# A change to a kernel

A Trainium2 kernel in raw Bass. Each change is traced through the code before it is run; then its result is given, and at the end why.

## The inputs

From the reference program:

~~~python
kernel_name = 'mk_cond_resid_d1_seqx_r4_8c6c49'
_drawn_inputs = setup_inputs
def setup_inputs(seed: int=0):
    np.random.seed(seed)
    _w = jnp.asarray
    def _rec_inputs():
        import jax
        import jax.numpy as jnp
        _rk = jax.random.key(seed)
        x = -0.0002928 + 1 * jax.random.normal(jax.random.fold_in(_rk, 1), (64, 64, 256), jnp.float32)
        _lenS = 64 - jax.random.randint(jax.random.fold_in(_rk, 7), (64,), 0, max(1, 64 // 4) + 1, jnp.int32)
        _lenS2 = 64 - jax.random.randint(jax.random.fold_in(_rk, 8), (64,), 0, max(1, 64 // 4) + 1, jnp.int32)
        cond_256 = -0.106481 + 1.03144 * jax.random.normal(jax.random.fold_in(_rk, 11), (64, 64), jnp.float32)
        return (x, cond_256)
    x, cond_256 = _rec_inputs()
    def _L0_cond_setup():
        import jax, jax.numpy as jnp
        import numpy as np
        TOP_K = 2
        EPS = 1e-06
        B, S, H, G, E, M = (2, 512, 256, 64, 8, 512)
        key = jax.random.key(seed)
        ks = jax.random.split(key, 16)
        s_h = 1.0 / np.sqrt(H)
        s_g = 1.0 / np.sqrt(G)
        s_m = 1.0 / np.sqrt(M)
        return {'x': jax.random.normal(ks[0], (B, S, H), jnp.float32), 'genre_embed': jax.random.normal(ks[1], (B, 1, G), jnp.float32), 'rms_w': jnp.ones((H,), jnp.float32), 'wg_W': jax.random.normal(ks[2], (H, E), jnp.float32) * s_h, 'wg_b': jnp.zeros((E,), jnp.float32), 'gg_W': jax.random.normal(ks[3], (G, E), jnp.float32) * s_g, 'gg_b': jnp.zeros((E,), jnp.float32), 'W1': jax.random.normal(ks[4], (E, H, M), jnp.float32) * s_h, 'b1': jnp.zeros((E, M), jnp.float32), 'W2': jax.random.normal(ks[5], (E, M, M), jnp.float32) * s_m, 'b2': jnp.zeros((E, M), jnp.float32), 'W3': jax.random.normal(ks[6], (E, M, H), jnp.float32) * s_m, 'b3': jnp.zeros((E, H), jnp.float32)}
    _L0_cond_all = _L0_cond_setup()
    _L0_cond_in = {k: v for k, v in _L0_cond_all.items() if k in ('rms_w', 'wg_W', 'wg_b', 'gg_W', 'gg_b', 'W1', 'b1', 'W2', 'b2', 'W3', 'b3')}
    del _L0_cond_all
    return {'x': x, 'cond_256': cond_256, 'L0_cond_rms_w': _L0_cond_in['rms_w'], 'L0_cond_wg_W': _L0_cond_in['wg_W'], 'L0_cond_wg_b': _L0_cond_in['wg_b'], 'L0_cond_gg_W': _L0_cond_in['gg_W'], 'L0_cond_gg_b': _L0_cond_in['gg_b'], 'L0_cond_W1': _L0_cond_in['W1'], 'L0_cond_b1': _L0_cond_in['b1'], 'L0_cond_W2': _L0_cond_in['W2'], 'L0_cond_b2': _L0_cond_in['b2'], 'L0_cond_W3': _L0_cond_in['W3'], 'L0_cond_b3': _L0_cond_in['b3']}
def setup_inputs(seed=0):
    import zlib
    import numpy as np
    out = dict(_drawn_inputs(seed))
    spreads = {'L0_cond_rms_w': (1.0, 0.2),
     'L0_cond_wg_b': (0.0, 0.1),
     'L0_cond_gg_b': (0.0, 0.1),
     'L0_cond_b1': (0.0, 0.32),
     'L0_cond_b2': (0.0, 0.1),
     'L0_cond_b3': (0.0, 0.1)}
    factors = {}
    for name, (base, spread) in spreads.items():
        noise = np.random.default_rng([zlib.crc32(name.encode()), seed]).standard_normal(out[name].shape)
        drawn = base * np.exp(spread * noise) if base else spread * noise
        out[name] = jnp.asarray(drawn.astype(out[name].dtype))
    for name, factor in factors.items():
        out[name] = (out[name] * factor).astype(out[name].dtype)
    return out
~~~

## The kernel

This version passes the check below. Parts that the changes do not touch are left out, as marked.

~~~python
from contextlib import ExitStack
import concourse.bass as bass
from concourse import mybir
ALU = mybir.AluOpType
ACT = mybir.ActivationFunctionType
AX = mybir.AxisListType
RED = bass.bass_isa.ReduceOp
F32 = mybir.dt.float32
F16 = mybir.dt.float16
I32 = mybir.dt.int32
U32 = mybir.dt.uint32
P = 128
E = 8
H = 256
M = 512
N = 4096
J = N // P
G = 64
KH = H // P
KM = M // P
T = 256
SUB = T // P
TILES = (2 * N - E) // T + E
COLS = TILES * SUB
MAXT = N // T
RING = 3
GROUPS = TILES // RING
assert TILES % RING == 0
CHUNK = 2048
CHUNKS = 2 * E
WE = 2 * CHUNK
W1_AT, W3_AT, W2_AT = 0, KH * M, KH * M + KM * H
STAGES = 3
PRM = 12 + H
TOP_LOG = 15
WSCALE = float(2.0 ** 14)
EPS = 1e-6
# ... lines 38 to 50 stand in the diff
    with ExitStack() as ctx:
        def sb(name, shape, dt):
            return ctx.enter_context(nc.sbuf_tensor(name, shape, dt))
        def sem(name):
            return ctx.enter_context(nc.semaphore(name))
        w_hi = sb("w_hi", [P, E * WE], F16)
        w_lo = sb("w_lo", [P, E * WE], F16)
        stage = sb("stage", [P, STAGES, CHUNK], F32)
        prm = sb("prm", [P, E, PRM], F32)
        area = sb("area", [P, J * H], F32)
        ident = sb("ident", [P, P], F32)
        tab_from = sb("tab_from", [P, COLS], I32)
        tab_to = sb("tab_to", [P, COLS], I32)
        tab_w = sb("tab_w", [P, COLS], F32)
        etile = sb("etile", [P, TILES], I32)
        cfrom = sb("cfrom", [P, RING, SUB], I32)
# ... lines 67 to 73 stand in the diff
        packed = sb("packed", [P, KH + KH * E + 2 * E * KM], F32)
        rmsw = packed[:, 0:KH]
        wg_in = packed[:, KH:KH + KH * E].rearrange("p (k e) -> p k e", k=KH)
        bias_in = packed[:, KH + KH * E:].rearrange("p (e c) -> p e c", e=E)
        wgs = sb("wgs", [P, KH, E], F32)
        cond_g = sb("cond_g", [G + 2, P + E], F32)
        cond_s, ggw_s = cond_g[:, 0:P], cond_g[:, P:P + E]
        sel_f = sb("sel_f", [P, 64], F32)
        ssq = sb("ssq", [P, J], F32)
        var = sb("var", [P, J], F32)[:, :]
        rstd = sb("rstd", [P, J], F32)[:, :]
        wsq = sb("wsq", [P, CHUNKS, 2], F32)
        fsq = sb("fsq", [P, CHUNKS, 2], F32)
        fpow = sb("fpow", [P, CHUNKS, 2], F32)
        expo = sb("expo", [P, E, 5], I32)
        scale = sb("scale", [P, E, 5], F32)
        inv_scale = sb("inv_scale", [P, E, 5], F32)
# ... lines 91 to 96 stand in the diff
        k_tile = sb("k_tile", [P, MAXT], F32)
        i_tile = sb("i_tile", [P, TILES], F32)
        part, whole = small[:, 0, :], small[:, 1, :]
        xmax, xmax_all = small[:, 2, 0:1], small[:, 3, 0:1]
# ... lines 101 to 107 stand in the diff
            return area[:, at[0] - cols:at[0]]
        h1_32, h2_32 = take(KM * T), take(KM * T)
        h1_hi, h1_lo, h2_hi, h2_lo = (take(KM * T // 2).bitcast(F16) for _ in range(4))
        xg = take(RING * SUB * H).rearrange("p (s u h) -> p s u h", s=RING, u=SUB)
        xt_hi, xt_lo = (take(KH * T // 2).bitcast(F16) for _ in range(2))
        y32 = take(SUB * H)
        yb = take(RING * SUB * H).rearrange("p (s u h) -> p s u h", s=RING, u=SUB)
# ... lines 115 to 121 stand in the diff
        cmp_n = take(E * MAXT)
# ... lines 123 to 130 stand in the diff
        wt = take(2 * J)
        wt_h = take(2 * J)
# ... lines 133 to 139 stand in the diff
        assert at[0] <= J * H
        def chunk_scale(q, a):
            which = 2 if q % 2 else a
            return scale[:, q // 2, which:which + 1]
# ... lines 144 to 149 stand in the diff
            return ap.rearrange("p (e j) -> p j e", e=E)
        def over_j(ap):
# ... lines 152 to 160 stand in the diff
        s_const = sem("s_const")
        s_cid = sem("s_cid")
        s_small = sem("s_small")
        s_x = [sem(f"s_x{c}") for c in range(4)]
        s_w = [sem(f"s_w{c}") for c in range(STAGES)]
        s_out0 = sem("s_out0")
        s_b3 = sem("s_b3")
# ... lines 168 to 174 stand in the diff
        s_wsq = sem("s_wsq")
        s_pool = sem("s_pool")
        s_wsc = sem("s_wsc")
        s_whi = sem("s_whi")
        s_low_p = sem("s_low_p")
        s_low_v = sem("s_low_v")
        s_dve = sem("s_dve")
        s_diff = sem("s_diff")
        s_exp = sem("s_exp")
        s_sel = sem("s_sel")
        s_cnt = sem("s_cnt")
        s_hot = sem("s_hot")
# ... lines 187 to 192 stand in the diff
        s_prm = sem("s_prm")
        s_cw = sem("s_cw")
        s_xg = [sem(f"s_xg{s}") for s in range(RING)]
# ... lines 196 to 204 left out
        s_h2h = sem("s_h2h")
        s_h2 = sem("s_h2")
        s_l3 = sem("s_l3")
# ... lines 208 to 223 stand in the diff
            sp.dma_start(packed[:, :], small_in).then_inc(s_small, 16)
            for c in range(4):
                js = J // 4
                sp.dma_start(area[:, c * js * H:(c + 1) * js * H],
                             x.rearrange("(p j) h -> p (j h)", p=P)[:, c * js * H:(c + 1) * js * H])\
                  .then_inc(s_x[c], 16)
            for q in range(CHUNKS):
# ... lines 231 to 233 left out
                if q == STAGES - 1:
                    sp.dma_start(prm[:, :, 12:PRM], b3.unsqueeze(0).to_broadcast([P, E, H])).then_inc(s_b3, 16)
                if q == EARLY + STAGES - 1:
                    sp.dma_start(out, x).then_inc(s_out0, 16)
        @block.gpsimd
        def _(pool):
            chain = [0]
            def link(ins):
                chain[0] += 1
                ins.then_inc(s_pool, 1)
                pool.wait_ge(s_pool, chain[0])
            link(pool.memset(ident[:, :], 0.0))
            pool.affine_select(out=ident[:, :], in_=ident[:, :], compare_op=ALU.not_equal, fill=1.0,
# ... lines 247 to 254 stand in the diff
            pool.iota(iota_c[:, :], pattern=[[1, COLS]], base=0, channel_multiplier=0,
                      allow_small_or_imprecise_dtypes=True).then_inc(s_const, 1)
            pool.iota(rank[:, :], pattern=[[-1, E]], base=E, channel_multiplier=0,
                      allow_small_or_imprecise_dtypes=True).then_inc(s_const, 1)
            def power_of_two(to, exponent, value):
                link(pool.tensor_scalar(exponent, value.bitcast(I32), 2.0 ** -MANT, BIAS + 50.0, ALU.mult, ALU.min))
                return pool.tensor_scalar(to.bitcast(I32), exponent, float(TOP_LOG), 2.0 ** MANT, ALU.add, ALU.mult)
            def inverse(to, exponent):
                return pool.tensor_scalar(to.bitcast(I32), exponent, -2.0 ** MANT,
                                          (2.0 * BIAS - TOP_LOG) * 2.0 ** MANT, ALU.mult, ALU.add)
            def weight_scales(q):
                e, to, w = q // 2, 2 * (q % 2), 2 - q % 2
                pool.wait_ge(s_wsq, 2 * q + 2)
                link(pool.partition_all_reduce(fsq[:, q, :], wsq[:, q, :], P, RED.add))
                if q % 2:
                    link(pool.tensor_tensor(fsq[:, q, 0:1], fsq[:, q, 0:1], fsq[:, q, 1:2], ALU.add))
                link(pool.tensor_tensor(fpow[:, q, 0:w], fsq[:, q, 0:w], halves[:, 0:w], ALU.pow))
                power_of_two(scale[:, e, to:to + w], expo[:, e, to:to + w], fpow[:, q, 0:w]).then_inc(s_wsc, 1)
            pool.iota(tokv[:, :], pattern=[[1, J]], base=-N // 2, channel_multiplier=J,
                      allow_small_or_imprecise_dtypes=True).then_inc(s_const, 1)
            pool.iota(k_tile[:, :], pattern=[[T, MAXT]], base=0, channel_multiplier=0,
                      allow_small_or_imprecise_dtypes=True).then_inc(s_const, 1)
            pool.iota(i_tile[:, :], pattern=[[1, TILES]], base=0, channel_multiplier=0,
                      allow_small_or_imprecise_dtypes=True).then_inc(s_const, 1)
            def parameters(first, n):
                es = slice(first, first + n)
                one, two = bound[:, es, 0], bound[:, es, 1]
                w1_sq, w2_sq = fsq[:, 2 * first:2 * (first + n):2, 0], fsq[:, 2 * first + 1:2 * (first + n):2, 0]
                link(pool.tensor_scalar(one, w1_sq, xmax4, None, ALU.mult))
                link(pool.tensor_tensor(one, one, whole[:, es], ALU.add))
                link(pool.tensor_tensor(two, one, w2_sq, ALU.mult))
                link(pool.tensor_tensor(two, two, whole[:, E + first:E + first + n], ALU.add))
                link(pool.tensor_tensor(bpow[:, es, :].rearrange("p e c -> p (e c)"),
                                        bound[:, es, :].rearrange("p e c -> p (e c)"), halves[:, 0:2 * n], ALU.pow))
                link(power_of_two(scale[:, es, 3:5], expo[:, es, 3:5], bpow[:, es, :]))
                link(inverse(inv_scale[:, es, :], expo[:, es, :]))
                c1, c2, c3 = (prm[:, es, c] for c in range(3))
                s1, s3, s2, sh1, sh2 = (scale[:, es, c] for c in range(5))
                inv_s1, inv_s3, inv_s2, inv_sh1, inv_sh2 = (inv_scale[:, es, c] for c in range(5))
                pool.tensor_scalar(c1, sh1, inv_sx, None, ALU.mult)
                pool.tensor_tensor(c2, sh2, inv_sh1, ALU.mult)
                pool.tensor_tensor(c3, inv_sh2, inv_s3, ALU.mult)
                for at, sh in ((4, sh1), (8, sh2)):
                    bias = prm[:, es, at:at + 4]
                    link(pool.tensor_tensor(bias, bias, sh.unsqueeze(2).to_broadcast([P, n, 4]), ALU.mult))
                pool.tensor_tensor(c1, c1, inv_s1, ALU.mult)
                return pool.tensor_tensor(c2, c2, inv_s2, ALU.mult)
            def low_parts(q):
                for a in range(2):
                    if by_gpsimd(q, a):
                        at_w = q * CHUNK + a * HALF
                        pool.wait_ge(s_whi, 2 * q + a + 1)
                        pool.tensor_tensor(w_lo[:, at_w:at_w + HALF], stage[:, q % STAGES, a * HALF:(a + 1) * HALF],
                                           w_hi[:, at_w:at_w + HALF], ALU.subtract).then_inc(s_low_p, 1)
            for c in range(4):
                pool.wait_ge(s_var, c + 1)
                js = slice(c * J // 4, (c + 1) * J // 4)
                pool.tensor_tensor(rstd[:, js], var[:, js], halves[:, js], ALU.pow).then_inc(s_pow, 1)
            for q in range(EARLY):
                weight_scales(q)
                if q == 0:
                    pool.wait_ge(s_norm, 1)
                    link(pool.partition_all_reduce(xmax_all, xmax, P, RED.max))
                    link(pool.partition_all_reduce(whole, part, P, RED.add))
                    link(pool.tensor_tensor(xpow, xmax_all, halves[:, 0:1], ALU.pow))
                    link(pool.tensor_scalar(xmax4, xmax_all, 4.0, None, ALU.mult))
# ... lines 321 to 332 stand in the diff
                pool.wait_ge(s_idx, copied)
                pool.sem_inc(s_own, 1)
                for u in range(SUB):
# ... lines 336 to 339 left out
            def copy_parameters(i, s):
                e = pool.value_load(etile[0:1, bass.ds(i, 1)], min_val=0, max_val=E - 1)
                pool.tensor_copy(cprm[:, s, :], prm[:, :, :].rearrange("p e c -> p (e c)")
                                 [:, bass.ds(e * PRM, PRM)]).then_inc(s_prm, 1)
            def add_rows(i, s):
                for u in range(SUB):
                    pool.indirect_dma_start(
                        out=out, out_offset=bass.IndirectOffsetOnAxis(ap=cto[:, s, u:u + 1].bitcast(U32), axis=0),
                        in_=yb[:, s, u, :], in_offset=None, bounds_check=N - 1, oob_is_err=False,
                        compute_op=ALU.add,
# ... lines 350 to 355 stand in the diff
                    copy_columns(cfrom[:, s, :], tab_from, i + 3, s_idx)
                    gather(i + 3, s, RING + 2 * i + 2)
# ... lines 358 to 367 stand in the diff
                pool.sem_inc(s_own, 1)
                if not first:
                    pool.wait_ge(s_add, i * SUB * 16)
                    pool.sem_inc(s_own, 1)
# ... lines 372 to 386 stand in the diff
            for s in range(RING):
                i = TILES - RING + s
                step(i, s, next2=i + 2 < TILES, next3=False)
            pool.wait_ge(s_add, TILES * SUB * 16)
        @block.scalar
        def _(act):
# ... lines 393 to 398 left out
            def squares(q):
                act.wait_ge(s_w[q % STAGES], 16 * (q // STAGES + 1))
                for a in range(2):
                    act.activation(unread(q * CHUNK + a * HALF, HALF), stage[:, q % STAGES, a * HALF:(a + 1) * HALF], ACT.Square,
                                   accum_out=wsq[:, q, a:a + 1]).then_inc(s_wsq, 1)
            def high_parts(q):
                act.wait_ge(s_wsc, q + 1)
                for a in range(2):
                    half = stage[:, q % STAGES, a * HALF:(a + 1) * HALF]
                    ins = act.activation(w_hi[:, q * CHUNK + a * HALF:q * CHUNK + (a + 1) * HALF], half, ACT.Copy,
                                         scale=chunk_scale(q, a))
                    if by_gpsimd(q, a):
                        ins = act.activation(half, half, ACT.Copy, scale=chunk_scale(q, a))
                    ins.then_inc(s_whi, 1)
            for q in range(EARLY):
# ... lines 414 to 416 left out
                if q == EXP_AFTER:
                    act.wait_ge(s_diff, 1)
                    act.activation(ex, cand_ex, ACT.Exp).then_inc(s_exp, 1)
            high_parts(EARLY - 1)
            squares(EARLY)
# ... lines 422 to 441 left out
            def step(i, s, late=None, next1=True, next2=True):
                activate(i, s, 1)
                if next1:
                    activate(i + 1, (s + 1) % RING, 0)
                if next2:
                    x_high(i + 2)
                if late is not None:
                    high_parts(late)
                    if late + 1 < CHUNKS:
                        squares(late + 1)
                weigh(i, s)
            act.wait_ge(s_tab, 1)
            act.wait_ge(s_sx, 1)
            act.sem_inc(s_y, 1)
            x_high(0)
# ... lines 457 to 463 stand in the diff
            for s in range(RING):
                i = TILES - RING + s
                step(i, s, next1=i + 1 < TILES, next2=i + 2 < TILES)
        @block.vector
        def _(dve):
            chain = [0]
            def link(ins):
                chain[0] += 1
                ins.then_inc(s_dve, 1)
                dve.wait_ge(s_dve, chain[0])
            def low_parts(q):
                for a in range(2):
                    if not by_gpsimd(q, a):
                        at_w = q * CHUNK + a * HALF
                        dve.wait_ge(s_whi, 2 * q + a + 1)
                        dve.scalar_tensor_tensor(
# ... lines 480 to 485 stand in the diff
            ins.then_inc(s_wgs, 1)
            dve.tensor_copy(prm[:, :, 4:12], bias_in)
            bsq = sel_f[:, 0:64].rearrange("p (l e c) -> p l e c", l=2, e=E)
            link(dve.tensor_tensor(bsq, bias_in.rearrange("p e (l c) -> p l e c", l=2),
                                   bias_in.rearrange("p e (l c) -> p l e c", l=2), ALU.mult))
            link(dve.tensor_reduce(part.rearrange("p (l e) -> p l e", l=2), bsq, AX.X, ALU.add))
            dve.tensor_scalar(part[:, 0:E], part[:, 0:E], 4.0, None, ALU.mult)
            link(dve.tensor_scalar(part[:, E:], part[:, E:], 2.0, None, ALU.mult))
            def variances(c):
# ... lines 495 to 523 stand in the diff
                link(dve.tensor_tensor(ej(cand), ej(cand), over_j(rank[:, :]), ALU.mult))
                link(dve.tensor_reduce(best, je(cand), AX.X, ALU.max))
                link(dve.tensor_tensor(ej(onehot), ej(cand), over_e(best), ALU.is_equal))
            pick(gate, m1, oh1, r1)
            link(dve.scalar_tensor_tensor(second, oh1, -3e38, gate, ALU.mult, ALU.add))
            pick(second, m2, oh2, r1)
            dve.tensor_tensor(cand_ex[:, 0:E * J].rearrange("p (e j) -> p e j", e=E), ej(gate), over_e(m1),
# ... lines 531 to 568 stand in the diff
            link(dve.tensor_scalar(wt[:, 0:J], rs, WSCALE, None, ALU.mult))
            link(dve.tensor_tensor(wt[:, J:2 * J], ex[:, E * J:], wt[:, 0:J], ALU.mult))
            link(dve.tensor_copy(values[:, :, 1], wt))
            link(dve.tensor_copy(wt_h, values[:, :, 1]))
            link(dve.tensor_tensor(values[:, :, 2], wt, wt_h, ALU.subtract))
            for b in range(2 * J // BATCH):
# ... lines 575 to 577 left out
                dve.tensor_tensor(hot_r[:, b % 2], iota_r[:, :].unsqueeze(1).to_broadcast([P, BATCH, P]),
                                  row16[:, ns].unsqueeze(2).to_broadcast([P, BATCH, P]), ALU.is_equal)
                link(dve.tensor_tensor(hot_c[:, b % 2], iota_c[:, :].unsqueeze(1).to_broadcast([P, BATCH, COLS]),
                                       col16[:, ns].unsqueeze(2).to_broadcast([P, BATCH, COLS]), ALU.is_equal))
# ... lines 582 to 600 stand in the diff
            def split(i, layer):
                full, half_done, signal = ((s_h1f, s_h1h, s_h1), (s_h2f, s_h2h, s_h2))[layer]
                h, hi, lo = ((h1_32, h1_hi, h1_lo), (h2_32, h2_hi, h2_lo))[layer]
                for b in range(2):
# ... lines 605 to 608 left out
                    dve.tensor_tensor(lo[:, cols], h[:, cols], hi[:, cols], ALU.subtract).then_inc(signal, 1)
            def finish(i, slot):
                dve.wait_ge(s_l3, i + 1)
                dve.wait_ge(s_y, 2 * i + 1)
                dve.scalar_tensor_tensor(
                    y32.rearrange("p (u h) -> p u h", u=SUB), ps_y[:, :].rearrange("p (u h) -> p u h", u=SUB),
                    cprm[:, slot, 2:3], cprm[:, slot, 12:PRM].unsqueeze(1).to_broadcast([P, SUB, H]),
                    ALU.mult, ALU.add).then_inc(s_y32, 1)
            def step(i, s, late=None, next1=True, next2=True):
                split(i, 1)
                if next1:
                    split(i + 1, 0)
                if next2:
                    x_low(i + 2)
                if late is not None:
                    low_parts(late)
                finish(i, s)
            dve.wait_ge(s_sx, 1)
            dve.sem_inc(s_y32, 1)
            x_low(0)
# ... lines 629 to 635 stand in the diff
            for s in range(RING):
                i = TILES - RING + s
                step(i, s, next1=i + 1 < TILES, next2=i + 2 < TILES)
        @block.tensor
        def _(pe):
            def transposes(jq):
                if jq % 2 == 0:
                    pe.wait_ge(s_x[jq // 2], 16)
                for k in range(KH):
                    u = KH * jq + k
                    if u >= 4:
                        pe.wait_ge(s_xts, u - 3)
                    for d in range(4):
                        ins = nc.tensor.transpose(bank[u % 4][:, d * P:(d + 1) * P],
# ... lines 650 to 674 stand in the diff
                for n in range(BATCH):
                    ins = nc.tensor.matmul(ps_slots, hot_r[:, b % 2, n, :], hot_q[:, b % 2, n].rearrange("p v c -> p (v c)"),
                                           start=(b == 0 and n == 0), stop=(b == 2 * J // BATCH - 1 and n == BATCH - 1))
                ins.then_inc(s_inv, 1)
            def transpose_x(i, slot, turn):
# ... lines 680 to 682 left out
                for k in range(KH):
                    for u in range(SUB):
                        ins = nc.tensor.transpose(ps_x[:, k * T + u * P:k * T + (u + 1) * P],
                                                  xg[:, slot, u, k * P:(k + 1) * P], ident[:, :])
                ins.then_inc(s_xp, 1)
            def weights_at(i):
                return pe.value_load(etile[0:1, bass.ds(i, 1)], min_val=0, max_val=E - 1) * WE
            def layer(w, first, chunks, parts, banks, signal):
                hi, lo = parts
                for m in range(KM):
                    for k in range(chunks):
                        at_w = first + k * M + m * P
                        cols = slice(k * T, (k + 1) * T)
                        for n, (wp, xp) in enumerate(((w_hi, hi), (w_hi, lo), (w_lo, hi))):
                            ins = nc.tensor.matmul(
                                banks[m // 2][:, (m % 2) * T:(m % 2 + 1) * T], wp[:, bass.ds(w + at_w, P)],
                                xp[:, cols], start=(k == 0 and n == 0), stop=(k == chunks - 1 and n == 2))
                    if m % 2:
                        ins.then_inc(signal, 1)
            def layer1(i, w):
# ... lines 703 to 705 left out
                layer(w, W1_AT, KH, (xt_hi, xt_lo), ps_h[0], s_l1)
# ... lines 707 to 709 left out
            def layer3(i, w):
                pe.wait_ge(s_h2, 2 * i + 2)
                pe.wait_ge(s_y32, i + 1)
                for u in range(SUB):
                    for k in range(KM):
                        cols = slice(k * T + u * P, k * T + (u + 1) * P)
                        for n, (hp, wp) in enumerate(((h2_hi, w_hi), (h2_hi, w_lo), (h2_lo, w_hi))):
                            ins = nc.tensor.matmul(
# ... lines 718 to 720 left out
                ins.then_inc(s_l3, 1)
            def step(i, s, turn, next1=True, next2=True):
                w = weights_at(i)
                layer2(i, w)
                if next1:
                    layer1(i + 1, weights_at(i + 1))
                if next2:
                    transpose_x(i + 2, (s + 2) % RING, turn + (s + 2) // RING + 1)
                layer3(i, w)
            pe.wait_ge(s_tab, 1)
# ... lines 731 to 733 left out
            for i in range(PEELED):
                step(i, i % RING, i // RING)
            wait_lows(pe, CHUNKS - 1)
            with pe.Fori(PEELED // RING, GROUPS - 1, 1) as g:
                for s in range(RING):
                    step(g * RING + s, s, g)
            for s in range(RING):
                i = TILES - RING + s
                step(i, s, GROUPS - 1, next1=i + 1 < TILES, next2=i + 2 < TILES)
def kernel(x, cond_256, L0_cond_rms_w, L0_cond_wg_W, L0_cond_wg_b, L0_cond_gg_W, L0_cond_gg_b,
# ... lines 744 to 755 left out
    x_rows = x.reshape(N, H)
    packed = np.concatenate([
        np.asarray(L0_cond_rms_w).reshape(KH, P).T,
        np.asarray(L0_cond_wg_W).reshape(KH, P, E).transpose(1, 0, 2).reshape(P, -1),
# ... lines 760 to 774 left out
~~~

## The check

Each version is built for the chip and then run in the instruction-level simulator with its race detector on. The run must end, and the outputs must be finite and agree with the reference within bounds. A version can fail by a data race, a semaphore race, a deadlock, NaN or inf, wrong values, a read of memory that it has not written, or a refusal by the build. The simulator fills memory that was never written with NaN and refuses most reads of bytes that still belong to an earlier tile.

## Change 1, to the kernel above

~~~diff
--- before.py
+++ after.py
@@ -38,13 +38,16 @@
 FAR = 1 << 20
 BATCH = 8
 HALF = CHUNK // 2
-EARLY = 10
-PEELED = CHUNKS - EARLY
-assert PEELED % RING == 0 and EARLY % 2 == 0 and all(2 * e + 1 < EARLY or 2 * e + 1 - EARLY <= e - 2 for e in range(E))
-SHARED = 4
-EXP_AFTER = 5
-CHUNKS_AT = {b: (SHARED + b,) for b in range(EARLY - SHARED)}
+EARLY = 12
+PEELED = 2 * RING
+assert EARLY % 2 == 0 and CHUNKS - EARLY < PEELED
+assert all(2 * e + 1 < EARLY or 2 * e + 1 - EARLY <= e - 2 for e in range(E))
+SHARED, MINE = 4, 10
+EXP_AFTER = 3
+BATCH_CHUNKS = {b: SHARED + b for b in range(MINE - SHARED)}
+LATE = {i: EARLY + i for i in range(CHUNKS - EARLY)}
 BIAS, MANT = 127, 23
+VARIANCES_AT = (1, 3, 4, 5)
 XT = 4
 Q4 = J // 4
 def build_moe(nc, x, small_in, cond_in, weights, b3, out):
@@ -67,7 +70,7 @@
         cto = sb("cto", [P, RING, SUB], I32)
         cw = sb("cw", [P, RING, SUB], F32)
         cprm = sb("cprm", [P, RING, PRM], F32)
-        before = sb("before", [P, P], F16)
+        behind = sb("behind", [P, P], F16)
         ones16 = sb("ones16", [P, P], F16)
         iota_r = sb("iota_r", [P, P], F16)
         iota_c = sb("iota_c", [P, COLS], F16)
@@ -91,6 +94,9 @@
         bound = sb("bound", [P, E, 2], F32)
         bpow = sb("bpow", [P, E, 2], F32)
         halves = sb("halves", [P, J], F32)
+        restart = sb("restart", [P, E * J], F32)
+        values = sb("values", [P, 2 * J, 3], F16)
+        rs_tmp = sb("rs_tmp", [P, J], F32)[:, :]
         rank = sb("rank", [P, E], F32)
         small = sb("small", [P, 7, 16], F32)
         tokv = sb("tokv", [P, J], F32)
@@ -101,7 +107,7 @@
         xmax4, xpow, xexpo = small[:, 3, 1:2], small[:, 4, 2:3], small[:, 4, 3:4].bitcast(I32)
         sx, inv_sx = small[:, 4, 0:1], small[:, 4, 1:2]
         ntile, tend = small[:, 5, 0:E], small[:, 5, E:2 * E]
-        ones8 = small[:, 6, 0:E]
+        ones8, genre = small[:, 6, 0:E], small[:, 6, E:2 * E]
         at = [0]
         def take(cols):
             at[0] += cols
@@ -115,7 +121,7 @@
         assert at[0] == J * H
         x_sb = area[:, :].rearrange("p (j h) -> p j h", j=J)
         at[0] = 0
-        gate, cand, oh1, oh2, total, upto, restart = (take(E * J) for _ in range(7))
+        gate, cand, oh1, oh2, upto = (take(E * J) for _ in range(5))
         second = take(E * J)
         ex = take(E * J + J)
         sel16 = take(E * J // 2).bitcast(F16)
@@ -123,8 +129,7 @@
         cmp_t = take(TILES * E)
         et_f = take(TILES)
         cand_ex = take(E * J + J)
-        tmp, m1, m2, r1, rs = (take(J) for _ in range(5))
-        genre = take(E)
+        m1, m2, r1, rs = (take(J) for _ in range(4))
         slot_f = take(2 * J)
         slot_i = take(2 * J).bitcast(I32)
         part_i = take(2 * J).bitcast(I32)
@@ -133,7 +138,7 @@
         code, pad, pos_f = take(COLS), take(COLS), take(COLS)
         wsum = take(COLS)
         col16, row16 = take(J).bitcast(F16), take(J).bitcast(F16)
-        values = take(3 * J).bitcast(F16).rearrange("p (n v) -> p n v", v=3)
+        pairs = area[:, at[0]:at[0] + 2 * E * J]
         hot_c = take(BATCH * COLS).bitcast(F16).rearrange("p (r n c) -> p r n c", r=2, n=BATCH)
         hot_r = take(BATCH * P).bitcast(F16).rearrange("p (r n c) -> p r n c", r=2, n=BATCH)
         hot_q = take(3 * BATCH * COLS).bitcast(F16).rearrange("p (r n v c) -> p r n v c", r=2, n=BATCH, v=3)
@@ -144,6 +149,7 @@
         def unread(first, n):
             return w_lo[:, first:first + n].bitcast(mybir.dt.bfloat16)
         xT = w_hi[:, E * WE - XT * 4 * 2 * P:].bitcast(F32).rearrange("p (r c) -> p r c", r=XT)
+        gates_t = w_lo[0:E, 8 * CHUNK:8 * CHUNK + 2 * N].bitcast(F32)
         def ej(ap):
             return ap.rearrange("p (e j) -> p e j", e=E)
         def je(ap):
@@ -152,9 +158,9 @@
             return ap.unsqueeze(2).to_broadcast([P, E, J])
         def over_e(ap):
             return ap.unsqueeze(1).to_broadcast([P, E, J])
-        bank = [ctx.enter_context(nc.psum_tensor(f"bank{b}", [P, 512], F32)) for b in range(7)]
-        ps_gate, ps_genre = bank[6][:, 0:E * J], bank[6][:, E * J:E * J + E]
-        ps_before, ps_total = bank[4][:, 0:E * J], bank[4][:, E * J:2 * E * J]
+        bank = [ctx.enter_context(nc.psum_tensor(f"bank{b}", [P, 512], F32)) for b in range(8)]
+        ps_gate, ps_genre = bank[6][:, 0:E * J], bank[7][:, 0:E]
+        ps_behind, ps_total = bank[4][:, 0:E * J], bank[4][:, E * J:2 * E * J]
         ps_slots = bank[3][:, 0:3 * COLS]
         ps_h = [[bank[0], bank[1]], [bank[2], bank[3]]]
         ps_x, ps_y = bank[4], bank[5]
@@ -168,7 +174,10 @@
         s_wgs = sem("s_wgs")
         s_xtp = sem("s_xtp")
         s_xts = sem("s_xts")
+        s_genre = sem("s_genre")
         s_gmm = sem("s_gmm")
+        s_gts = sem("s_gts")
+        s_gate = sem("s_gate")
         s_ssq = sem("s_ssq")
         s_var = sem("s_var")
         s_pow = sem("s_pow")
@@ -187,6 +196,7 @@
         s_inv = sem("s_inv")
         s_norm = sem("s_norm")
         s_sx = sem("s_sx")
+        s_from = sem("s_from")
         s_tab = sem("s_tab")
         s_own = sem("s_own")
         s_idx = sem("s_idx")
@@ -208,16 +218,16 @@
         s_y32 = sem("s_y32")
         s_y = sem("s_y")
         s_add = sem("s_add")
+        def by_gpsimd(q, a):
+            return q < SHARED or (q < MINE and a == 0)
         def lows(q):
-            shared = min(max(q + 1 - SHARED, 0), EARLY - SHARED)
-            return 2 * min(q + 1, SHARED) + shared, shared + 2 * max(q + 1 - EARLY, 0)
+            by_pool = sum(by_gpsimd(c, a) for c in range(q + 1) for a in range(2))
+            return by_pool, 2 * (q + 1) - by_pool
         def wait_lows(engine, q):
             by_pool, by_dve = lows(q)
             engine.wait_ge(s_low_p, by_pool)
             if by_dve:
                 engine.wait_ge(s_low_v, by_dve)
-        def by_gpsimd(q, a):
-            return q < SHARED or (q < EARLY and a == 0)
         block = ctx.enter_context(nc.Block())
         @block.sync
         def _(sp):
@@ -247,8 +257,8 @@
                                base=0, pattern=[[-1, P]], channel_multiplier=1).then_inc(s_cid, 1)
             link(pool.memset(halves[:, :], -0.5))
             pool.memset(ones16[:, :], 1.0).then_inc(s_const, 1)
-            link(pool.memset(before[:, :], 1.0))
-            pool.affine_select(out=before[:, :], in_=before[:, :], compare_op=ALU.is_gt, fill=0.0,
+            link(pool.memset(behind[:, :], 0.0))
+            pool.affine_select(out=behind[:, :], in_=behind[:, :], compare_op=ALU.is_gt, fill=-1.0,
                                base=0, pattern=[[1, P]], channel_multiplier=-1).then_inc(s_const, 1)
             pool.iota(iota_r[:, :], pattern=[[1, P]], base=0, channel_multiplier=0,
                       allow_small_or_imprecise_dtypes=True).then_inc(s_const, 1)
@@ -321,12 +331,10 @@
                     link(power_of_two(sx, xexpo, xpow))
                     link(inverse(inv_sx, xexpo))
                     pool.memset(prm[:, :, 3:4], 0.0).then_inc(s_sx, 1)
-                else:
+                elif q <= MINE:
                     low_parts(q - 1)
-            low_parts(EARLY - 1)
-            link(parameters(0, EARLY // 2))
-            pool.wait_ge(s_tab, 1)
-            pool.wait_ge(s_b3, 16)
+                if q == EARLY - 2:
+                    parameters(0, EARLY // 2 - 1)
             def copy_columns(to, table, i, signal):
                 pool.tensor_copy(to, table[:, bass.ds(i * SUB, SUB)]).then_inc(signal, 1)
             def gather(i, s, copied):
@@ -350,6 +358,8 @@
                     ).then_inc(s_add, 16)
             def step(i, s, first=False, late=None, next2=True, next3=True):
                 s2 = (s + 2) % RING
+                if late is not None:
+                    weight_scales(late)
                 copy_columns(cto[:, s, :], tab_to, i, s_idx)
                 if next3:
                     pool.wait_ge(s_xp, i + 1)
@@ -358,10 +368,8 @@
                 else:
                     last = TILES - RING
                     pool.wait_ge(s_idx, RING + 2 * last + (i - last) + 1)
-                if late is not None:
-                    weight_scales(late)
-                    if late % 2:
-                        link(parameters(late // 2, 1))
+                if late is not None and late % 2:
+                    link(parameters(late // 2, 1))
                 if next2:
                     copy_parameters(i + 2, s2)
                 pool.wait_ge(s_y, 2 * i + 3)
@@ -372,15 +380,19 @@
                 if next2:
                     copy_columns(cw[:, s2, :], tab_w, i + 2, s_cw)
                 add_rows(i, s)
+            pool.wait_ge(s_from, 1)
             for i in range(RING):
                 copy_columns(cfrom[:, i, :], tab_from, i, s_idx)
                 gather(i, i, i + 1)
+            pool.wait_ge(s_tab, 1)
+            pool.wait_ge(s_b3, 16)
+            link(parameters(EARLY // 2 - 1, 1))
             for i in range(2):
                 copy_parameters(i, i)
                 copy_columns(cw[:, i, :], tab_w, i, s_cw)
             pool.wait_ge(s_out0, 16)
             for i in range(PEELED):
-                step(i, i % RING, first=(i == 0), late=EARLY + i)
+                step(i, i % RING, first=(i == 0), late=LATE.get(i))
             with pool.Fori(PEELED // RING, GROUPS - 1, 1) as g:
                 for s in range(RING):
                     step(g * RING + s, s)
@@ -457,7 +469,7 @@
             activate(0, 0, 0)
             x_high(1)
             for i in range(PEELED):
-                step(i, i % RING, late=EARLY + i)
+                step(i, i % RING, late=LATE.get(i))
             with act.Fori(PEELED // RING, GROUPS - 1, 1) as g:
                 for s in range(RING):
                     step(g * RING + s, s)
@@ -480,6 +492,13 @@
                             w_lo[:, at_w:at_w + HALF], stage[:, q % STAGES, a * HALF:(a + 1) * HALF],
                             chunk_scale(q, a), w_hi[:, at_w:at_w + HALF], ALU.mult, ALU.subtract)\
                             .then_inc(s_low_v, 1)
+            dve.memset(ones8, 1.0)
+            link(dve.memset(restart[:, :], 1.0))
+            link(dve.memset(ej(restart[:, :])[:, :, 0:1], 0.0))
+            dve.wait_ge(s_const, 8)
+            link(dve.tensor_scalar(tokv[P // 2:P, :], tokv[P // 2:P, :], 1.0, None, ALU.add))
+            for k in range(2):
+                dve.tensor_copy(values[:, k * J:(k + 1) * J, 0], tokv[:, :])
             dve.wait_ge(s_small, 2 * 16)
             for k in range(KH):
                 ins = dve.tensor_scalar(wgs[:, k, :], wg_in[:, k, :], rmsw[:, k:k + 1], None, ALU.mult)
@@ -495,29 +514,34 @@
                 js = slice(c * J // 4, (c + 1) * J // 4)
                 dve.wait_ge(s_ssq, (c + 1) * J // 4)
                 dve.tensor_scalar(var[:, js], ssq[:, js], 1.0 / H, EPS, ALU.mult, ALU.add).then_inc(s_var, 1)
+            def newton():
+                dve.wait_ge(s_pow, 4)
+                link(dve.tensor_tensor(rs_tmp, rstd, rstd, ALU.mult))
+                link(dve.tensor_tensor(rs_tmp, rs_tmp, var, ALU.mult))
+                link(dve.tensor_scalar(rs_tmp, rs_tmp, -0.5, 1.5, ALU.mult, ALU.add))
+                link(dve.tensor_tensor(rstd, rstd, rs_tmp, ALU.mult))
+            def gates_out(jq):
+                dve.wait_ge(s_gmm, 2 * jq + 2)
+                dve.tensor_copy(gates_t[:, jq * 4 * P:(jq + 1) * 4 * P], bank[4 + jq % 2][0:E, :]).then_inc(s_gts, 1)
             for jq in range(Q4):
                 for k in range(KH):
                     u = KH * jq + k
                     dve.wait_ge(s_xtp, u + 1)
                     if u >= XT:
-                        dve.wait_ge(s_gmm, (u - XT) // KH + 1)
+                        dve.wait_ge(s_gmm, u - XT + 1)
                     dve.tensor_copy(xT[:, u % XT, :], bank[u % 4][:, :]).then_inc(s_xts, 1)
-                if jq >= 3 and jq % 2:
-                    variances((jq - 3) // 2)
-            variances(3)
+                if jq >= 1:
+                    gates_out(jq - 1)
+                if jq in VARIANCES_AT:
+                    variances(VARIANCES_AT.index(jq))
             dve.tensor_reduce(xmax, ssq[:, :], AX.X, ALU.max).then_inc(s_norm, 1)
-            dve.wait_ge(s_gmm, Q4 + 1)
-            dve.wait_ge(s_pow, 4)
-            dve.wait_ge(s_pow, 4)
-            link(dve.tensor_tensor(tmp, rstd, rstd, ALU.mult))
-            link(dve.tensor_tensor(tmp, tmp, var, ALU.mult))
-            link(dve.tensor_scalar(tmp, tmp, -0.5, 1.5, ALU.mult, ALU.add))
-            link(dve.tensor_tensor(rstd, rstd, tmp, ALU.mult))
+            dve.wait_ge(s_genre, 1)
+            link(dve.tensor_copy(genre, ps_genre))
+            newton()
+            gates_out(Q4 - 1)
+            dve.wait_ge(s_gate, 1)
             link(dve.tensor_tensor(ej(gate), ps_gate.rearrange("p (j e) -> p e j", e=E), over_e(rstd), ALU.mult))
-            link(dve.tensor_copy(genre, ps_genre))
             link(dve.tensor_tensor(ej(gate), ej(gate), over_j(genre), ALU.add))
-            dve.wait_ge(s_const, 8)
-            link(dve.tensor_scalar(tokv[P // 2:P, :], tokv[P // 2:P, :], 1.0, None, ALU.add))
             def pick(scores, top, onehot, best):
                 link(dve.tensor_reduce(top, je(scores), AX.X, ALU.max))
                 link(dve.tensor_tensor(ej(cand), ej(scores), over_e(top), ALU.is_equal))
@@ -531,38 +555,28 @@
                               ALU.subtract)
             dve.tensor_tensor(cand_ex[:, E * J:], m2, m1, ALU.subtract).then_inc(s_diff, 1)
             dve.tensor_tensor(sel16, oh1, oh2, ALU.add).then_inc(s_sel, 1)
-            link(dve.memset(restart, 1.0))
-            link(dve.memset(ej(restart)[:, :, 0:1], 0.0))
             dve.wait_ge(s_cnt, 1)
-            link(dve.tensor_copy(total, ps_total))
-            link(dve.tensor_tensor_scan(upto, restart, total, 0.0, ALU.mult, ALU.add))
+            link(dve.tensor_tensor_scan(upto, restart[:, :], ps_total, 0.0, ALU.mult, ALU.add))
             count = ej(upto)[:, :, J - 1:J]
             link(dve.tensor_tensor(cmp_n.rearrange("p (e k) -> p e k", e=E), count.to_broadcast([P, E, MAXT]),
                                    k_tile[:, :].unsqueeze(1).to_broadcast([P, E, MAXT]), ALU.is_gt))
             link(dve.tensor_reduce(ntile, cmp_n.rearrange("p (e k) -> p e k", e=E), AX.X, ALU.add))
             link(dve.tensor_scalar(ntile, ntile, 1.0, None, ALU.max))
-            link(dve.memset(ones8, 1.0))
             link(dve.tensor_tensor_scan(tend, ones8, ntile, 0.0, ALU.mult, ALU.add))
-            link(dve.tensor_tensor(cmp_t.rearrange("p (i e) -> p i e", e=E),
-                                   i_tile[:, :].unsqueeze(2).to_broadcast([P, TILES, E]),
-                                   tend.unsqueeze(1).to_broadcast([P, TILES, E]), ALU.is_ge))
-            link(dve.tensor_reduce(et_f, cmp_t.rearrange("p (i e) -> p i e", e=E), AX.X, ALU.add))
-            link(dve.tensor_scalar(etile[:, :], et_f, float(E - 1), None, ALU.min))
             link(dve.tensor_tensor(ntile, tend, ntile, ALU.subtract))
             link(dve.tensor_scalar(ntile, ntile, float(T), None, ALU.mult))
-            link(dve.tensor_tensor(upto, upto, total, ALU.subtract))
-            link(dve.tensor_tensor(upto, upto, ps_before, ALU.add))
+            link(dve.tensor_tensor(upto, upto, ps_behind, ALU.add))
             link(dve.tensor_tensor(ej(upto), ej(upto), over_j(ntile), ALU.add))
-            for k, oh in enumerate((oh1, oh2)):
-                link(dve.tensor_tensor(cand, oh, upto, ALU.mult))
-                link(dve.tensor_reduce(slot_f[:, k * J:(k + 1) * J], je(cand), AX.X, ALU.add))
+            both = area[:, 2 * E * J:4 * E * J].rearrange("p (k c) -> p k c", k=2)
+            link(dve.tensor_tensor(pairs.rearrange("p (k c) -> p k c", k=2), both,
+                                   upto.unsqueeze(1).to_broadcast([P, 2, E * J]), ALU.mult))
+            link(dve.tensor_reduce(slot_f.rearrange("p (k j) -> p k j", k=2),
+                                   pairs.rearrange("p (k e j) -> p k j e", k=2, e=E), AX.X, ALU.add))
             link(dve.tensor_copy(slot_i, slot_f))
-            link(dve.tensor_scalar(part_i, slot_i, P - 1, None, ALU.bitwise_and))
-            link(dve.tensor_copy(row16, part_i))
+            dve.tensor_scalar(part_i, slot_i, P - 1, None, ALU.bitwise_and)
             link(dve.tensor_scalar(slot_i, slot_i, P.bit_length() - 1, None, ALU.logical_shift_right))
+            dve.tensor_copy(row16, part_i)
             link(dve.tensor_copy(col16, slot_i))
-            for k in range(2):
-                dve.tensor_copy(values[:, k * J:(k + 1) * J, 0], tokv[:, :])
             dve.wait_ge(s_exp, 1)
             link(dve.tensor_reduce(rs, je(ex[:, 0:E * J]), AX.X, ALU.add))
             link(dve.reciprocal(rs, rs))
@@ -582,19 +596,26 @@
                 ins = dve.tensor_tensor(hot_q[:, b % 2], hot_c[:, b % 2].unsqueeze(2).to_broadcast([P, BATCH, 3, COLS]),
                                         values[:, ns, :].unsqueeze(3).to_broadcast([P, BATCH, 3, COLS]), ALU.mult)
                 ins.then_inc(s_hot, 1)
-                for q in CHUNKS_AT.get(b, ()):
-                    low_parts(q)
+                if b in BATCH_CHUNKS:
+                    low_parts(BATCH_CHUNKS[b])
+            link(dve.tensor_tensor(cmp_t.rearrange("p (i e) -> p i e", e=E),
+                                   i_tile[:, :].unsqueeze(2).to_broadcast([P, TILES, E]),
+                                   tend.unsqueeze(1).to_broadcast([P, TILES, E]), ALU.is_ge))
+            link(dve.tensor_reduce(et_f, cmp_t.rearrange("p (i e) -> p i e", e=E), AX.X, ALU.add))
+            link(dve.tensor_scalar(etile[:, :], et_f, float(E - 1), None, ALU.min))
             dve.wait_ge(s_inv, 2 * J // BATCH)
             inv = ps_slots.rearrange("p (v c) -> p v c", v=3)
-            link(dve.tensor_copy(code, inv[:, 0, :]))
-            link(dve.tensor_scalar(pos_f, code, 0.0, None, ALU.is_gt))
-            link(dve.tensor_scalar(pad, code, 0.0, float(FAR), ALU.is_equal, ALU.mult))
-            link(dve.scalar_tensor_tensor(code, code, float(N // 2), pos_f, ALU.add, ALU.subtract))
-            dve.tensor_copy(tab_from[:, :], code)
+            link(dve.tensor_scalar(pos_f, inv[:, 0, :], 0.0, None, ALU.is_gt))
+            link(dve.scalar_tensor_tensor(code, inv[:, 0, :], float(N // 2), pos_f, ALU.add, ALU.subtract))
+            link(dve.tensor_copy(tab_from[:, :], code))
+            dve.sem_inc(s_from, 1)
+            link(dve.tensor_scalar(pad, inv[:, 0, :], 0.0, float(FAR), ALU.is_equal, ALU.mult))
             dve.tensor_tensor(tab_to[:, :], code, pad, ALU.add)
             link(dve.tensor_copy(wsum, inv[:, 2, :]))
             link(dve.tensor_tensor(wsum, wsum, inv[:, 1, :], ALU.add))
             dve.tensor_scalar(tab_w[:, :], wsum, 1.0 / WSCALE, None, ALU.mult).then_inc(s_tab, 1)
+            for q in range(MINE, EARLY):
+                low_parts(q)
             def x_low(i):
                 dve.wait_ge(s_xhi, i + 1)
                 dve.scalar_tensor_tensor(xt_lo, ps_x[:, :], sx, xt_hi, ALU.mult, ALU.subtract).then_inc(s_xs, 1)
@@ -629,7 +650,7 @@
             split(0, 0)
             x_low(1)
             for i in range(PEELED):
-                step(i, i % RING, late=EARLY + i)
+                step(i, i % RING, late=LATE.get(i))
             with dve.Fori(PEELED // RING, GROUPS - 1, 1) as g:
                 for s in range(RING):
                     step(g * RING + s, s)
@@ -650,25 +671,34 @@
                                                   x_sb[:, 4 * jq + d, k * P:(k + 1) * P], ident[:, :])
                     ins.then_inc(s_xtp, 1)
             def gates(jq):
-                pe.wait_ge(s_xts, KH * (jq + 1))
-                for d in range(4):
-                    j = 4 * jq + d
-                    for k in range(KH):
-                        ins = nc.tensor.matmul(ps_gate[:, j * E:(j + 1) * E],
-                                               xT[:, (KH * jq + k) % XT, d * P:(d + 1) * P], wgs[:, k, :],
-                                               start=(k == 0), stop=(k == KH - 1))
-                ins.then_inc(s_gmm, 1)
+                if jq >= 2:
+                    pe.wait_ge(s_gts, jq - 1)
+                for k in range(KH):
+                    u = KH * jq + k
+                    pe.wait_ge(s_xts, u + 1)
+                    nc.tensor.matmul(bank[4 + jq % 2][0:E, :], wgs[:, k, :], xT[:, u % XT, :],
+                                     start=(k == 0), stop=(k == KH - 1)).then_inc(s_gmm, 1)
+            def gates_back(jq):
+                pe.wait_ge(s_gts, jq + 1)
+                for j in range(4 * jq, 4 * jq + 4):
+                    ins = nc.tensor.transpose(ps_gate[:, j * E:(j + 1) * E], gates_t[:, j * P:(j + 1) * P],
+                                              ident[0:E, 0:E])
+                return ins
             pe.wait_ge(s_cid, 1)
             transposes(0)
             pe.wait_ge(s_wgs, 1)
+            nc.tensor.matmul(ps_genre, cond_s, ggw_s, start=True, stop=True).then_inc(s_genre, 1)
             for jq in range(1, Q4):
                 transposes(jq)
                 gates(jq - 1)
+                if jq >= 2:
+                    gates_back(jq - 2)
             gates(Q4 - 1)
-            nc.tensor.matmul(ps_genre, cond_s, ggw_s, start=True, stop=True).then_inc(s_gmm, 1)
+            gates_back(Q4 - 2)
+            gates_back(Q4 - 1).then_inc(s_gate, 1)
             pe.wait_ge(s_const, 8)
             pe.wait_ge(s_sel, 1)
-            nc.tensor.matmul(ps_before, before[:, :], sel16, start=True, stop=True)
+            nc.tensor.matmul(ps_behind, behind[:, :], sel16, start=True, stop=True)
             nc.tensor.matmul(ps_total, ones16[:, :], sel16, start=True, stop=True).then_inc(s_cnt, 1)
             for b in range(2 * J // BATCH):
                 pe.wait_ge(s_hot, b + 1)
~~~

### Trace

1. Hunks in order.
- Constants: `EARLY` 10→12, `PEELED` stays 6, `MINE=10`, `EXP_AFTER=3`, `LATE={0:12,…,3:15}`, `VARIANCES_AT`.
- `before`→`behind`; `restart`, `values`, `rs_tmp`, `genre` leave `area`; `total` goes; `pairs` aliases `hot_c`.
- `gates_t` is an fp32 view in `w_lo[0:E]`; bank 7 is added for `ps_genre`.
- New semaphores `s_genre`, `s_gts`, `s_gate`, `s_from`; `lows` recounted.
- Pool: `behind` fill −1; `parameters(0,5)` inside the early loop, unlinked; `weight_scales(late)` first in `step`; gathers on `s_from`.
- DVE: memsets and `tokv` first; `newton`, `gates_out`; scan from `ps_total`; `both`/`pairs`; `etile` later; tables read PSUM directly; `low_parts(10,11)` after `s_tab`.
- PE: gates computed transposed into banks 4 and 5, then transposed back into bank 6.

2. Counts. TILES = 8184//256+8 = 39, COLS = 78, Q4 = 8. `lows(15)`: pool 8+6 = 14, DVE 18. Pool runs `low_parts(0..9)`, giving 14; DVE gives 6 (q 4..9) + 4 + 8 = 18. These agree. The assertion: e=6 gives 1≤4, e=7 gives 3≤5. SBUF grows about 1.5 KiB per partition; the growth is small.

3. `gates_t` bytes. It covers F16 columns 16384..24575 of `w_lo`, chunks 8..11, partitions 0..7. ScalarE's `squares(q)` dumps into `unread(q * CHUNK + a * HALF, HALF)`, the same chunk. Can `squares(8)` overlap `gates_out` or `gates_back`? It waits `s_w[2]` ≥ 48, the DMA of chunk 8 into slot 2, which held chunk 5. The DVE half of chunk 5 is `low_parts(5)` at batch b=1, after `dve.wait_ge(s_gate, 1)`, which follows the last `gates_back`. The slot-reuse wait in lines 231–233 is left out. With `EXP_AFTER=3`, ScalarE also passes `act.wait_ge(s_diff, 1)` before `squares(4)` and later, and `s_diff` comes after `s_gate`. That printed line closes chunks 8..11. Lines 393–398 (the `ssq` squares) are left out, so their dump target is not judged.

4. Gate pipeline. `gates(jq)` writes bank[4 + jq%2], 512 columns, one bank, after `s_xts` ≥ u+1. For jq=2, bank 4 is reused after `s_gts` ≥ 1, the copy `gates_out(0)`. For jq=7, `s_gts` ≥ 6 frees bank 5 from jq=5. The xT slot u%4 is overwritten after `s_gmm` ≥ u−3, the matmul of u−4. Deadlock? DVE at jq=1 copies u=2,3, then `gates_out(0)` needs `s_gmm` ≥ 2; PE issues transposes(1), gates(0), which needs `s_xts` ≥ 2. At jq=2 PE's `gates_back(0)` needs `s_gts` ≥ 1, given at DVE jq=1. `gates_back(7)` needs `s_gts` = 8, from `gates_out(7)` after `newton`, which needs `s_pow` 4 from variances at jq 1,3,4,5. No cycle arises. `ps_behind` in bank 4 is written after `s_sel`, long after `gates_out(6)`. `ps_genre` sits alone in bank 7 behind `s_genre`; `s_wgs` follows `s_small`.

5. Slot arithmetic. `behind[p,c]` keeps 0 where c−p>0 and is −1 where c≤p, so `ps_behind[c]` = −Σ over p≥c. Inclusive scan + behind = exclusive scan + total − Σ(p≥c) = exclusive scan + Σ(p<c), the old value. `both` is area columns 512..1023, which are `oh1`,`oh2` in the order gate, cand, oh1, oh2. The scan takes one PSUM input only. `pairs` (512 columns) is consumed by a linked reduce before `hot_c` is written. `tend` survives until the moved `cmp_t`.

6. Unlinked DVE pair. `tensor_scalar(part_i, slot_i, …and)` is followed by the linked shift that overwrites `slot_i`; `row16` reads `part_i` after that link. The write-after-read on `slot_i` has no semaphore between, only the in-order DVE queue. The Trainium skill, "VectorE: DVE Perf Modes", warns about same-engine read-after-write, and on write-after-read it does not say. This remains a possible race.

7. `s_from` and early gathers. `link(tensor_copy(tab_from…))` waits for completion before `dve.sem_inc(s_from, 1)`, so the table is complete. The gathers write `xg`, area columns 4096..5631 (h: 2048 + 2048). What DVE still touches: code, pad, wsum. Layout: 1280+256+288+128 = 1952; cmp_n 128 → 2080; cmp_t 312, et_f 39, cand_ex 288 → 2719; 128 → 2847; five of 64 → 3167; four of 78 → 3479; 64 → 3543. `hot_c` ends 4167, `hot_r` 5191, `hot_q` 7063. These overlap `xg`, but PE's last read precedes `s_inv` = 8, which DVE waits on before `s_from`. code, pad, wsum lie below 4096, clear of `xg`.

8. The same tiles against `h1_32` (0..1023) and `h1_hi` (2048…): ScalarE starts after `s_tab`. DVE's `low_parts(10,11)` touch only stage, `scale` and weights.

9. `parameters(0, 5)` at q=10. It needs `fsq` for chunks 0..9 and `expo` columns 0..2 of experts 0..4, all written by earlier pool `weight_scales`. `power_of_two(...).then_inc(s_wsc)` is not linked, but the links inside `weight_scales(10)` follow it. Its last two writes, `c1` and `c2`, are unlinked; `weight_scales(11)` follows with links, and `copy_parameters` comes after `link(parameters(5,1))`. Expert 5's `expo` from `weight_scales(11)` is read by `inverse` after several links. Both close through later links on the same queue.

10. Early-loop deadlock? Pool at q=10: `weight_scales(10)` needs `squares(10)`, chunk 10 in slot 1 after lows of chunk 7 (DVE b=3). Then `low_parts(9)` needs `high_parts(9)`. q=11 needs chunk 11 after lows of 8 (b=4, pool at q=9). `squares(12)` needs lows of 9 (b=5). DVE's `low_parts(10)` and `(11)` need `s_whi` 22 and 24; `high_parts(11)` needs `s_wsc` 12, given before pool waits on `s_from`. ScalarE then passes `s_tab`. DVE's `s_exp` wait needs ScalarE at q=3, which needs chunk 3 after pool's `low_parts(0)` at q=1, independent of DVE's batches. No cycle.

11. Late chunks. Pool step 0 begins with `weight_scales(12)`, needing `squares(12)`, issued before `s_tab`. Step 1 needs `squares(13)` from ScalarE step 0, chunk 13 after lows of 10. It precedes `weigh(0)`, which pool step 0 awaits anyway. `parameters(6,1)` at step 1 precedes `copy_parameters(3)`; expert 6 starts at tile ≥ 6, expert 7 at tile ≥ 7 with parameters at step 3. Weights of expert 5 (chunks 10, 11): PE tile ≥ 5 follows `x_low(0)`, which DVE issues after `low_parts(11)`. PE's peeled steps reach `layer1(6)` at i=5; chunks 12, 13 lows came at DVE steps 0, 1, ordered through `s_h1`/`s_y32` waits of later steps.

12. `etile` is written, linked, before `s_tab`; PE and pool read it after `s_tab`. `ps_slots` (bank 3) reads finish before `s_tab`, and PE's layer writes come after it. `values[:,:,0]` unlinked copies are followed by many links before `hot_q`.

13. Weighing. No certain fault turned up. The possible ones are the unlinked write-after-read on `slot_i` and the unseen `ssq` dump target against `gates_t`. The riskiest new access is `gates_t` inside `w_lo`, closed by `act.wait_ge(s_diff, 1)` after `s_gate`; next the early gathers over `hot_r`, closed by `dve.wait_ge(s_inv, …)`. The version is expected to pass.

Verdict before the run: it passes the check (chance of passing: 66 in 100).

### Result

The version passed the check.

## Why change 1 passed

A near version failed with a data race:

~~~text
PsumBankConflict: PSUM bank conflict (core 0): DVE READ(bank6) and the earlier PE WRITE(bank6) both use PSUM bank 6, partitions 0-31, and nothing orders them: the earlier instruction is PE instruction #103 and engine DVE is only synchronized with PE instructions through #99.
Prior Instruction I-2136 :  PE Matmult out=[dt.float32@bank6_set+184:[[512, 128], [1, 8]]] in=[dt.float32@ident_set:[[128, 8], [1, 8]], dt.float32@w_lo_set+11136:[[16384, 8], [1, 128]]] start_tensor_calc=True stop_tensor_calc=True is_transpose=True tile_size=(32, 128) tile_position=(0, 0) 
[cut]
~~~

From that version to this one:

~~~diff
--- before.py
+++ after.py
@@ -159,6 +159,6 @@
         def over_e(ap):
             return ap.unsqueeze(1).to_broadcast([P, E, J])
-        bank = [ctx.enter_context(nc.psum_tensor(f"bank{b}", [P, 512], F32)) for b in range(7)]
-        ps_gate, ps_genre = bank[6][:, 0:E * J], bank[6][:, E * J:E * J + E]
+        bank = [ctx.enter_context(nc.psum_tensor(f"bank{b}", [P, 512], F32)) for b in range(8)]
+        ps_gate, ps_genre = bank[6][:, 0:E * J], bank[7][:, 0:E]
         ps_behind, ps_total = bank[4][:, 0:E * J], bank[4][:, E * J:2 * E * J]
         ps_slots = bank[3][:, 0:3 * COLS]
~~~

The tightest place is `link(dve.tensor_copy(genre, ps_genre))`. The change moves it ahead of `dve.wait_ge(s_gate, 1)`, behind only `dve.wait_ge(s_genre, 1)`, while PE is still issuing the `gates_back` transposes into `ps_gate` in bank 6. The line that keeps it right is `ps_genre = bank[7][:, 0:E]`.

The near version kept `bank[6][:, E * J:E * J + E]`, columns 256 to 263. The message names the write, I-2136: a transpose from `w_lo` into `bank6_set+184`, which is j = 23, the last of `gates_back(5)`. It gives the reader only as a DVE read of bank 6. That read is the `genre` copy, since the other DVE read of the bank, from `ps_gate`, follows `dve.wait_ge(s_gate, 1)`, which comes after the last `gates_back`. The columns are disjoint, but bank and quadrant (partitions 0-31) are shared.

The rule comes from the Trainium skill, "PSUM — Partial Sum Buffer": two engines on one bank × quadrant collide even at different addresses, with an error status and wrong reads. The message agrees. Not run on a chip.

The kernel before the change also had `ps_genre` in bank 6. There `dve.wait_ge(s_gmm, Q4 + 1)` came first, met by the genre matmul, PE's last write to that bank.

The trace in hindsight. The forecast was right. Step 4 decided it: "`ps_genre` sits alone in bank 7 behind `s_genre`", though step 13 ranked other accesses as riskier. The sums of step 7 hold. Step 9 does not mention the unlinked write of `c3`, which the two linked `bias` products inside `parameters` follow. Step 10 rested on left-out slot-reuse lines, step 11 on left-out layer waits. The run raised no race on `slot_i` or the `ssq` dump; that settles the simulator only.

To carry over. When a PSUM read moves ahead of the wait that used to follow PE's last write to its bank, list every PE write to that bank that can still be in flight. Disjoint columns do not separate two engines on one bank × quadrant; another bank or a semaphore does.
